# A change to a kernel

A Trainium2 kernel in Tile for eight cores. Each change is traced through the code before it is run; then its result is given, and at the end why.

## The inputs

From the reference program:

~~~python
kernel_name = 'mk_hybrid_d1_jaxref_r4_33d7ad'
~~~

The reference program's inputs, by name, type and shape, before any split over the cores:

~~~text
L0_attn_a_x: bfloat16 [8, 1024, 256]
L0_attn_a_wq: bfloat16 [256, 256]
L0_attn_a_bq: bfloat16 [256]
L0_attn_a_wk: bfloat16 [256, 256]
L0_attn_a_bk: bfloat16 [256]
L0_attn_a_wv: bfloat16 [256, 256]
L0_attn_a_bv: bfloat16 [256]
L0_attn_a_wo: bfloat16 [256, 256]
L0_attn_a_bo: bfloat16 [256]
L0_attn_a_w3d: bfloat16 [3, 256]
L0_attn_a_b3d: bfloat16 [3]
L0_attn_b_Wkqv: bfloat16 [16, 256, 48]
L0_attn_b_bkqv: bfloat16 [16, 48]
L0_ffn_W_r: bfloat16 [256, 256]
L0_ffn_W_k: bfloat16 [256, 256]
L0_ffn_W_v: bfloat16 [256, 256]
L0_ffn_mu_r: bfloat16 [256]
L0_ffn_mu_k: bfloat16 [256]
~~~

## The kernel

This version passes the check below.

~~~python
import concourse.bass as bass
import concourse.tile as tile
from concourse import mybir
F = mybir.ActivationFunctionType
A = mybir.AluOpType
AX = mybir.AxisListType
f32 = mybir.dt.float32
bf = mybir.dt.bfloat16
GROUPS = [list(range(8))]
EPS = 1e-5
def input_shard_spec():
    return {"L0_attn_a_x": (("core_a", "core_b", "hbm"), None, None)}
class K:
    def __init__(self, tc, ins, outs):
        self.tc, self.nc, self.ins, self.outs = tc, tc.nc, ins, outs
    def dep(self, later, earlier, why="order"):
        self.tc.add_manual_dep(
            later.ins, earlier.ins.name,
            mybir.DependencyInfo(mybir.DependencyClass.NoSync, mybir.DependencyReason.DATA),
            reason=why)
    def cp(self, eng, out, in_):
        return self.nc.scalar.copy(out, in_) if eng == "a" else self.nc.vector.tensor_copy(out, in_)
    def load(self):
        nc, c, ins = self.nc, self.c, self.ins
        x = ins["L0_attn_a_x"].rearrange("o (t p) d -> p (o t) d", p=128)
        self.x1 = c.tile([128, 8, 256], bf, name="x1")
        for b in range(4):
            nc.sync.dma_start(out=self.x1[:, 2 * b:2 * b + 2, :], in_=x[:, 2 * b:2 * b + 2, :])
        self.w3 = c.tile([3, 256], bf, name="w3")
        nc.scalar.dma_start(out=self.w3[:], in_=ins["L0_attn_a_w3d"][:, :])
        self.nat, self.cols = {}, {}
        def nat(n, key):
            t = c.tile([128, 2, 256], bf, name="nat_" + n)
            nc.scalar.dma_start(out=t[:], in_=ins[key].rearrange("(c p) d -> p c d", p=128))
            self.nat[n] = t
        def col(n, key):
            t = c.tile([128, 2], bf, name="col_" + n)
            nc.sync.dma_start(out=t[:], in_=ins[key].rearrange("(c p) -> p c", p=128))
            self.cols[n] = t
        nat("wo", "L0_attn_a_wo")
        nat("wv", "L0_attn_a_wv")
        col("bv", "L0_attn_a_bv")
        self.bo = c.tile([1, 256], bf, name="bo")
        nc.sync.dma_start(out=self.bo[:], in_=ins["L0_attn_a_bo"].rearrange("(o d) -> o d", o=1))
        col("muk", "L0_ffn_mu_k")
        col("mur", "L0_ffn_mu_r")
        nat("wk", "L0_ffn_W_k")
        nat("wr", "L0_ffn_W_r")
        nat("wz", "L0_ffn_W_v")
        self.bk = c.tile([1, 16, 48], bf, name="bk")
        nc.sync.dma_start(out=self.bk[:], in_=ins["L0_attn_b_bkqv"].rearrange("(o h) f -> o h f", o=1))
        self.wq_nat = c.tile([128, 2, 16, 48], bf, name="wq_nat")
        wsrc = ins["L0_attn_b_Wkqv"].rearrange("h (c p) f -> p c h f", p=128)
        for cc in range(2):
            nc.sync.dma_start(out=self.wq_nat[:, cc], in_=wsrc[:, cc])
    def consts(self):
        nc, c = self.nc, self.c
        nc.scalar.preload_act_table_set("sqrt_and_others")
        idt = c.tile([128, 128], bf, name="idt")
        nc.vector.memset(idt[:], 1.0)
        nc.gpsimd.affine_select(idt[:], idt[:], pattern=[[1, 128]], compare_op=A.is_equal, fill=0.0,
                                base=0, channel_multiplier=-1)
        self.idt = idt
        self.mhalf = c.tile([128, 8], f32, name="mhalf")
        nc.vector.memset(self.mhalf[:], -0.5)
        self.RQ = c.tile([128, 8, 18], bf, name="RQ")
        self.RK = c.tile([128, 8, 18], bf, name="RK")
        nc.vector.memset(self.RQ[:], 1.0)
        nc.vector.memset(self.RK[:], 1.0)
        self.Vp = c.tile([128, 8, 257], bf, name="Vp")
        nc.vector.memset(self.Vp[:, :, 256:257], 1.0)
    def consts_late(self):
        nc, c = self.nc, self.c
        self.e0 = c.tile([128, 128], bf, name="e0")
        nc.gpsimd.memset(self.e0[:], 0.0)
        nc.gpsimd.memset(self.e0[0:1, :], 1.0)
        self.xnT = []
        for l in range(2):
            t = c.tile([128, 2, 1026], bf, name=f"xnT_f{l}")
            nc.gpsimd.memset(t[:, :, 0:2], 0.0)
            self.xnT.append(t)
        self.V = c.tile([128, 8, 16, 17], bf, name="V")
        nc.gpsimd.memset(self.V[:, :, :, 16:17], 1.0)
    def transposed(self, name):
        nc = self.nc
        src = self.nat[name]
        p = self.pm.tile([128, 2, 256], bf, tag="m", name="wT_ps")
        for dc in range(2):
            for cc in range(2):
                nc.tensor.transpose(p[:, cc, dc * 128:dc * 128 + 128], src[:, dc, cc * 128:cc * 128 + 128], self.idt[:])
        return p
    def weights_a(self):
        nc, c = self.nc, self.c
        p = self.pm.tile([128, 2, 4], bf, tag="m", name="w3_ps")
        for cc in range(2):
            nc.tensor.transpose(p[:, cc, 0:3], self.w3[:, cc * 128:cc * 128 + 128], self.idt[0:3, 0:3])
        self.w3T = c.tile([128, 2, 3], bf, name="w3T")
        nc.vector.tensor_copy(self.w3T[:], p[:, :, 0:3])
    def weights_vo1(self):
        nc, c = self.nc, self.c
        p = self.transposed("wo")
        self.woT = c.tile([128, 2, 256], bf, name="woT")
        nc.scalar.copy(self.woT[:], p[:])
    def weights_vo2(self):
        nc, c = self.nc, self.c
        woT = self.woT
        p = self.pm.tile([128, 2, 256], f32, tag="m", name="wvo_ps")
        for cc in range(2):
            for ec in range(2):
                nc.tensor.matmul(p[:, cc, :], lhsT=self.nat["wv"][:, ec, cc * 128:cc * 128 + 128], rhs=woT[:, ec, :],
                                 start=ec == 0, stop=ec == 1)
        self.wvo = c.tile([128, 2, 256], bf, name="wvo")
        nc.scalar.copy(self.wvo[:], p[:])
        pb = self.pm.tile([1, 256], f32, tag="m", name="ba_ps")
        for ec in range(2):
            nc.tensor.matmul(pb[:], lhsT=self.cols["bv"][:, ec:ec + 1], rhs=woT[:, ec, :], start=ec == 0, stop=False)
        nc.tensor.matmul(pb[:], lhsT=self.idt[0:1, 0:1], rhs=self.bo[:], start=False, stop=True)
        self.ba = c.tile([128, 256], bf, name="ba")
        nc.gpsimd.memset(self.ba[:], 0.0)
        nc.scalar.copy(self.ba[0:1, :], pb[:])
    def weights_ffn1(self, k):
        nc, c = self.nc, self.c
        n, mu = (("wk", "muk"), ("wr", "mur"))[k]
        m32 = c.tile([128, 2, 2], f32, name="mu_" + n)
        nc.gpsimd.tensor_copy(m32[:, 0, :], self.cols[mu][:])
        nc.gpsimd.tensor_scalar(m32[:, 1, :], self.cols[mu][:], -1.0, 1.0, A.mult, A.add)
        p = self.transposed(n)
        w = c.tile([128, 2, 2, 256], bf, name="fw_" + n)
        for s in range(2):
            for cc in range(2):
                nc.scalar.activation(w[:, s, cc, :], p[:, cc, :], F.Copy, scale=m32[:, s, cc:cc + 1])
        self.fw[n] = w
    def weights_ffn2(self):
        nc, c = self.nc, self.c
        p = self.transposed("wz")
        w = c.tile([128, 2, 256], bf, name="fw_wz")
        nc.scalar.activation(w[:], p[:], F.Copy, scale=0.5)
        self.fw["wz"] = w
    def weights_qkv(self):
        nc, c = self.nc, self.c
        self.wv_ = c.tile([128, 3, 2, 256], bf, name="wkqv")
        for f in range(3):
            for cc in range(2):
                nc.gpsimd.tensor_copy(self.wv_[:, f, cc].rearrange("p (h f) -> p h f", f=16),
                                      self.wq_nat[:, cc, :, 16 * f:16 * f + 16])
        self.bV = c.tile([128, 256], bf, name="bV")
        nc.gpsimd.memset(self.bV[:], 0.0)
        nc.gpsimd.tensor_copy(self.bV[0:1].rearrange("p (h f) -> p h f", f=16), self.bk[:, :, 32:48])
        bq = c.tile([1, 256], bf, name="bq")
        nc.gpsimd.tensor_copy(bq[:].rearrange("p (h f) -> p h f", f=16), self.bk[:, :, 16:32])
        ind = c.tile([128, 8], bf, name="ind")
        nc.gpsimd.memset(ind[:], 0.25)
        nc.gpsimd.affine_select(ind[:], ind[:], pattern=[[-16, 8]], compare_op=A.is_ge, fill=0.0, base=0,
                                channel_multiplier=1)
        nc.gpsimd.affine_select(ind[:], ind[:], pattern=[[16, 8]], compare_op=A.is_ge, fill=0.0, base=15,
                                channel_multiplier=-1)
        self.mq = c.tile([128, 2], f32, name="mq")
        nc.vector.reduce_sum(self.mq[:], ind[:].rearrange("p (r e) -> p e r", e=2), axis=AX.X)
        pb = self.pm.tile([128, 2], f32, tag="m", name="bq_ps")
        for g in range(2):
            nc.tensor.matmul(pb[:, g:g + 1], lhsT=bq[:, 128 * g:128 * g + 128], rhs=self.e0[0:1, 0:1], start=True, stop=True)
        self.bQ = c.tile([128, 2, 2], f32, name="bQ")
        nc.vector.tensor_tensor(self.bQ[:], pb[:, :, None].broadcast_to([128, 2, 2]),
                                self.mq[:, None, :].broadcast_to([128, 2, 2]), A.mult)
    def stats(self, x, nt, tag=""):
        nc, w = self.nc, self.w
        st = w.tile([128, 2, 6], f32, tag="st" + tag, name="st")
        mv = w.tile([128, 2, 2], f32, tag="mv" + tag, name="mv")
        rs = w.tile([128, 2], f32, tag="rs" + tag, name="rs")
        ve = w.tile([128, 2], f32, tag="ve" + tag, name="ve")
        for t in range(nt):
            nc.vector.bn_stats(st[:, t, :], x[t])
        for t in range(nt):
            nc.vector.bn_aggr(mv[:, t, :], st[:, t, :])
        nc.vector.tensor_scalar(ve[:, 0:nt], mv[:, 0:nt, 1], EPS, None, A.add)
        nc.gpsimd.tensor_tensor(rs[:, 0:nt], ve[:, 0:nt], self.mhalf[:, 0:nt], A.pow)
        return mv, rs
    def normT(self, x, nt, dst, ms, evac="d", tag="m"):
        nc, w = self.nc, self.w
        mv, rs = ms
        p = self.pm.tile([128, 2, 256], bf, tag="m", name="lnT_ps")
        for t in range(nt):
            xn = w.tile([128, 256], bf, tag="xn", name="xn")
            nc.vector.tensor_scalar(xn[:], x[t], mv[:, t, 0:1], rs[:, t:t + 1], A.subtract, A.mult)
            for cc in range(2):
                nc.tensor.transpose(p[:, cc, t * 128:t * 128 + 128], xn[:, cc * 128:cc * 128 + 128], self.idt[:])
        self.cp(evac, dst, p[:, :, 0:nt * 128])
    def ln(self, x, nt, dst, evac="d"):
        self.normT(x, nt, dst, self.stats(x, nt), evac)
    def pos(self):
        nc, w = self.nc, self.w
        nt = 8
        p = self.pm.tile([128, nt, 3], f32, tag="m", name="pos_ps")
        for t in range(nt):
            for cc in range(2):
                a = 128 * t
                nc.tensor.matmul(p[:, t, :], lhsT=self.aT[:, cc, a:a + 128], rhs=self.w3T[:, cc], start=cc == 0, stop=cc == 1)
        Q, R = self.RQ, self.RK
        Qv = Q[:, :, 0:12].rearrange("p t (a b j) -> p t a b j", a=2, b=2)
        Rv = R[:, :, 0:12].rearrange("p t (a b j) -> p t b a j", a=2, b=2)
        pb = p[:, :, None, :].broadcast_to([128, nt, 2, 3])
        pt = w.tile([128, nt, 3], f32, tag="ptl", name="ptl")
        pq = w.tile([128, nt, 3], f32, tag="pq", name="pq")
        sv = w.tile([128, nt, 1], f32, tag="sv", name="sv")
        sr = w.tile([128, nt, 1], f32, tag="sr", name="sr")
        nc.vector.tensor_copy(Qv[:, :, 0], pb)
        nc.vector.tensor_tensor(Qv[:, :, 1], pb, Qv[:, :, 0], A.subtract)
        nc.vector.tensor_tensor(pt[:], Qv[:, :, 0, 0], Qv[:, :, 1, 0], A.add)
        nc.vector.tensor_scalar(Rv[:, :, 0], Qv[:, :, 0], -2.0, None, A.mult)
        nc.vector.tensor_tensor(pq[:], pt[:], pt[:], A.mult)
        nc.vector.tensor_scalar(Rv[:, :, 1], Qv[:, :, 1], -2.0, None, A.mult)
        nc.vector.reduce_sum(sv[:], pq[:], axis=AX.X)
        nc.vector.tensor_copy(Q[:, :, 12:13], sv[:])
        nc.vector.tensor_tensor(sr[:], sv[:], Q[:, :, 12:13], A.subtract)
        nc.vector.tensor_copy(Q[:, :, 13:14], sr[:])
        nc.vector.tensor_tensor(Q[:, :, 14:15], sr[:], Q[:, :, 13:14], A.subtract)
        nc.vector.tensor_copy(R[:, :, 15:18], Q[:, :, 12:15])
    def posT(self, b):
        nc = self.nc
        ps = self.pm.tile([18, 2, 256], bf, tag="m", name="posT_ps")
        for t in range(2):
            i = 2 * b + t
            nc.tensor.transpose(ps[:, 0, 128 * t:128 * t + 128], self.RQ[:, i], self.idt[:])
            nc.tensor.transpose(ps[:, 1, 128 * t:128 * t + 128], self.RK[:, i], self.idt[:])
        self.cp("d" if b % 2 == 0 else "a", self.RT[:, :, 256 * b:256 * b + 256], ps[:])
    def g_vproj(self, b, e):
        nc = self.nc
        p = self.pm.tile([128, 2, 256], f32, tag="m", name="vp_ps")
        for t in range(2):
            for cc in range(2):
                nc.tensor.matmul(p[:, t, :], lhsT=self.aT[:, cc, 256 * b + 128 * t:256 * b + 128 * t + 128],
                                 rhs=self.wvo[:, cc, :], start=cc == 0, stop=False)
            nc.tensor.matmul(p[:, t, :], lhsT=self.e0[:], rhs=self.ba[:], start=False, stop=True)
            yield 768, 0
        self.cp(e, self.Vp[:, 2 * b:2 * b + 2, 0:256], p[:])
    def dist(self, b):
        nc, w = self.nc, self.w
        n = 512 * b + 384
        d = self.c.tile([128, n], f32, name=f"dist{b}")
        out = []
        blocks = [(j, 256 * b, 256, 256 * j) for j in range(2 * b + 1)] + [(2 * b + 1, 256 * b + 128, 128, 256 * (2 * b + 1))]
        for lo in range(0, n, 1024):
            hi = min(n, lo + 1024)
            s = self.ps.tile([128, 1024], f32, tag="s", name="sq_ps")
            for (j, q0, nq, off) in blocks:
                if lo <= off < hi:
                    nc.tensor.matmul(s[:, off - lo:off - lo + nq], lhsT=self.RT[:, 1, 128 * j:128 * j + 128],
                                     rhs=self.RT[:, 0, q0:q0 + nq], start=True, stop=True)
            nc.vector.tensor_scalar(d[:, lo:hi], s[:, 0:hi - lo], 0.0, None, A.max)
            out.append(nc.scalar.activation(d[:, lo:hi], d[:, lo:hi], F.Sqrt))
        self.d[b] = d
        return out
    def expa(self, b):
        nc = self.nc
        n = 512 * b + 384
        P = self.c.tile([128, n], bf, name=f"Pa{b}")
        out = [nc.scalar.activation(P[:], self.d[b][:], F.Exp, scale=-0.25)]
        for t in range(2):
            off = 256 * (2 * b) if t == 0 else 256 * (2 * b + 1)
            nc.gpsimd.affine_select(P[:, off:off + 128], P[:, off:off + 128], pattern=[[1, 128]], compare_op=A.is_ge,
                                    fill=0.0, base=0, channel_multiplier=-1)
        self.Pa[b] = P
        return out
    def g_ava(self, b):
        nc, w = self.nc, self.w
        P = self.Pa[b]
        mvs = self.lnbufs(2)
        for t in range(2):
            i = 2 * b + t
            o = self.pm.tile([128, 257], f32, tag="m", name="oa_ps")
            for j in range(i + 1):
                off = 256 * j + 128 * t if j <= 2 * b else 256 * j
                nc.tensor.matmul(o[:], lhsT=P[:, off:off + 128], rhs=self.Vp[:, j, :], start=j == 0, stop=j == i)
                if j % 3 == 2 and j < i:
                    yield 768, 0
            yield 257 * (i % 3 + 1), 0
            rd = w.tile([128, 1], f32, tag="rd", name="rd")
            nc.vector.reciprocal(rd[:], o[:, 256:257])
            nc.vector.scalar_tensor_tensor(self.x2[:, i, :], o[:, 0:256], rd[:], self.x1[:, i, :], A.mult, A.add)
    def lnbufs(self, nt):
        return None
    def g_ln(self, x, nt, dst, e):
        ms = self.stats(x, nt)
        yield 0, 2600 if nt == 2 else 1900
        nc, w = self.nc, self.w
        mv, rs = ms
        p = self.pm.tile([128, 2, 256], bf, tag="m", name="lnT_ps")
        xns = []
        for t in range(nt):
            xn = w.tile([128, 256], bf, tag="xn", name="xn")
            nc.vector.tensor_scalar(xn[:], x[t], mv[:, t, 0:1], rs[:, t:t + 1], A.subtract, A.mult)
            xns.append(xn)
        yield 0, 300
        for t in range(nt):
            for cc in range(2):
                nc.tensor.transpose(p[:, cc, t * 128:t * 128 + 128], xns[t][:, cc * 128:cc * 128 + 128], self.idt[:])
        yield 256 * nt, 0
        self.cp(e, dst, p[:, :, 0:nt * 128])
        yield 0, 700
    def g_ffn(self, l, xin, xout, i0, nt, e):
        nc, w = self.nc, self.w
        T = self.xnT[l]
        n = nt * 128
        t0 = 2 + 128 * i0
        yield from self.g_ln([xin[:, i0 + t, :] for t in range(nt)], nt, T[:, :, t0:t0 + n], e)
        pk = self.pm.tile([128, 2, 256], f32, tag="m", name="k_ps")
        q = 0
        for m in range(2):
            for s in range(2):
                for cc in range(2):
                    nc.tensor.matmul(pk[:, m, 0:n], lhsT=self.fw["wk"][:, s, cc, 128 * m:128 * m + 128],
                                     rhs=T[:, cc, t0 - s:t0 - s + n], start=(s == 0 and cc == 0), stop=(s == 1 and cc == 1))
                    q += n
                    if q >= 768:
                        yield q, 0
                        q = 0
        kr = w.tile([128, 2, n], bf, tag="kr", name="kr")
        if e == "a":
            nc.scalar.activation(kr[:], pk[:, :, 0:n], F.Relu)
        else:
            nc.vector.tensor_scalar(kr[:], pk[:, :, 0:n], 0.0, None, A.max)
        k2 = w.tile([128, 2, n], bf, tag="k2", name="k2")
        nc.vector.tensor_tensor(k2[:], kr[:], kr[:], A.mult)
        pr = self.pm.tile([128, 2, 256], f32, tag="m", name="r_ps")
        for t in range(nt):
            for s in range(2):
                for cc in range(2):
                    a = t0 - s + 128 * t
                    nc.tensor.matmul(pr[:, t, :], lhsT=T[:, cc, a:a + 128], rhs=self.fw["wr"][:, s, cc, :],
                                     start=(s == 0 and cc == 0), stop=(s == 1 and cc == 1))
                    q += 256
                    if q >= 768:
                        yield q, 0
                        q = 0
        if q:
            yield q, 0
        th = w.tile([128, nt, 256], bf, tag="th", name="th")
        act = nc.scalar.activation(th[:], pr[:, 0:nt, :], F.Tanh, scale=0.5)
        if l == 0:
            self.later.append(act)
        pv = self.pm.tile([128, 2, 256], f32, tag="m", name="v_ps")
        for t in range(nt):
            for m in range(2):
                nc.tensor.matmul(pv[:, t, :], lhsT=k2[:, m, 128 * t:128 * t + 128], rhs=self.fw["wz"][:, m, :],
                                 start=m == 0, stop=m == 1)
            yield 512, 0
        u = w.tile([128, nt, 256], bf, tag="u", name="u")
        nc.vector.scalar_tensor_tensor(u[:], th[:], 1.0, pv[:, 0:nt, :], A.add, A.mult)
        nc.vector.tensor_tensor(xout, u[:], xin[:, i0:i0 + nt, :], A.add)
    def g_qkv(self, b, e):
        nc = self.nc
        sl = slice(256 * b, 256 * b + 256)
        yield from self.g_ln([self.x3[:, 2 * b + t, :] for t in range(2)], 2, self.bT[:, :, sl], e)
        wk, wq, wv = self.wv_[:, 0], self.wv_[:, 1], self.wv_[:, 2]
        pq = self.pm.tile([128, 2, 256], f32, tag="m", name="qq_ps")
        for g in range(2):
            for cc in range(2):
                nc.tensor.matmul(pq[:, g, :], lhsT=wq[:, cc, 128 * g:128 * g + 128], rhs=self.bT[:, cc, sl],
                                 start=cc == 0, stop=cc == 1)
            yield 512, 0
        for g in range(2):
            for h in range(2):
                if e == "a" and g == 1:
                    nc.scalar.activation(self.QT[:, g, h, sl], pq[:, g, :], F.Identity, bias=self.bQ[:, g, h:h + 1],
                                         scale=self.mq[:, h:h + 1])
                else:
                    nc.vector.tensor_scalar(self.QT[:, g, h, sl], pq[:, g, :], self.mq[:, h:h + 1], self.bQ[:, g, h:h + 1],
                                            A.mult, A.add)
        pk = self.pm.tile([128, 2, 256], f32, tag="m", name="kk_ps")
        for g in range(2):
            for cc in range(2):
                nc.tensor.matmul(pk[:, g, :], lhsT=wk[:, cc, 128 * g:128 * g + 128], rhs=self.bT[:, cc, sl],
                                 start=cc == 0, stop=cc == 1)
            yield 512, 0
        self.cp(e, self.KT[:, :, sl], pk[:])
        p = self.pm.tile([128, 2, 256], f32, tag="m", name="vv_ps")
        for t in range(2):
            for cc in range(2):
                a = 256 * b + 128 * t
                nc.tensor.matmul(p[:, t, :], lhsT=self.bT[:, cc, a:a + 128], rhs=wv[:, cc, :], start=cc == 0, stop=False)
            nc.tensor.matmul(p[:, t, :], lhsT=self.e0[:], rhs=self.bV[:], start=False, stop=True)
            yield 768, 0
        self.cp(e, self.V[:, 2 * b:2 * b + 2, :, 0:16], p[:].rearrange("p t (h f) -> p t h f", f=16))
        yield 0, 600
    def g_layer1(self, b, e):
        yield from self.g_vproj(b, e)
        self.later.extend(self.expa(b))
        yield 0, 1200 + 400 * b
        yield from self.g_ava(b)
        yield from self.g_ffn(0, self.x2, self.x3[:, 2 * b:2 * b + 2, :], 2 * b, 2, e)
        yield from self.g_qkv(b, e)
        self.done.add(b)
    def steps(self):
        out = []
        for i in range(8):
            for P in range(2):
                for jj in range(i + 1):
                    out.append((i, i if jj == 0 else jj - 1, P))
        return out
    def score(self, st):
        i, j, P = st
        qs, ks = slice(128 * i, 128 * i + 128), slice(128 * j, 128 * j + 128)
        s = self.ps.tile([128, 2, 2, 256], f32, tag="s", name="s_ps")
        for g in range(2):
            for r in range(2):
                rg = 2 * P + r
                rows = slice(32 * rg, 32 * rg + 32)
                self.nc.tensor.matmul(s[:, r, g, :], lhsT=self.KT[rows, g, ks], rhs=self.QT[rows, g, :, qs],
                                      start=True, stop=True, tile_position=(32 * rg, 0))
        return s
    def expb(self, st, s):
        i, j, P = st
        nc = self.nc
        p = self.pp.tile([128, 8, 128], bf, tag="p", name="p")
        nc.scalar.activation(p[:].rearrange("p h q -> p (h q)"), s[:].rearrange("p r g n -> p (r g n)"), F.Exp)
        if j == i:
            nc.gpsimd.affine_select(p[:], p[:], pattern=[[0, 8], [1, 128]], compare_op=A.is_ge, fill=0.0, base=0,
                                    channel_multiplier=-1)
        return p
    def avb(self, st, p):
        i, j, P = st
        nc, w = self.nc, self.w
        if self.avcnt.get(i, 0) == 0:
            self.av = self.pa.tile([128, 16, 17], f32, tag="av", name="av")
        n = self.avcnt.get(i, 0)
        self.avcnt[i] = n + 1
        total = 2 * (i + 1)
        av = self.av
        for r in range(2):
            for g in range(2):
                for e in range(2):
                    h = 8 * g + 2 * (2 * P + r) + e
                    q = 4 * r + 2 * g + e
                    nc.tensor.matmul(av[:, h, :], lhsT=p[:, q, :], rhs=self.V[:, j, h, :],
                                     start=n == 0 and q == 0, stop=n == total - 1 and q == 7, skip_group_check=True)
        if n == total - 1:
            rd = w.tile([128, 16], f32, tag="rdb", name="rdb")
            nc.vector.reciprocal(rd[:], av[:, :, 16])
            o = w.tile([128, 256], bf, tag="ob", name="ob")
            nc.vector.tensor_tensor(o[:].rearrange("p (h f) -> p h f", f=16), av[:, :, 0:16],
                                    rd[:, :, None].broadcast_to([128, 16, 16]), A.mult)
            nc.vector.tensor_tensor(self.x4[:, i, :], o[:], self.x3[:, i, :], A.add)
            self.tiles_done.add(i)
    def g_out(self, cc, k, i0, nt):
        yield from self.g_ffn(1, self.x4, self.x5[k][:], i0, nt, "d")
        self.gather(cc, k, i0, nt)
    def dummy(self, n):
        if self.fill is None:
            self.fill = self.pa.tile([128, 512], f32, tag="av", name="fill")
        for _ in range(n):
            self.nc.tensor.matmul(self.fill[:], lhsT=self.idt[:], rhs=self.x1[:, 0:2, :], start=True, stop=True)
    def main(self, cc):
        self.done, self.tiles_done, self.avcnt, self.fill = set(), set(), {}, None
        steps = self.steps()
        RATE = 0.52
        pe = act = 0.0
        work = [[self.g_layer1(b, "a" if b < 2 else "d"), 0.0, b] for b in range(4)]
        outs = list(enumerate(self.chunks))
        pend = []
        free = [0.0, 0.0]
        nexts = 0
        while work or nexts < len(steps) or pend or outs:
            while outs and all(t in self.tiles_done for t in range(outs[0][1][0], sum(outs[0][1]))):
                k, (i0, nt) = outs.pop(0)
                work.append([self.g_out(cc, k, i0, nt), pe + 1000, 10 + k])
            cand = []
            if nexts < len(steps) and steps[nexts][0] // 2 in self.done:
                cand.append((free[0], 0, None))
            if pend:
                cand.append((min(x[0] for x in pend), 1, None))
            for it in work[:2 if nexts == 0 else 3]:
                cand.append((it[1], 2 + it[2], it))
            ready = [x for x in cand if x[0] <= pe]
            if not ready:
                t = min(x[0] for x in cand)
                if nexts == 0 and t - pe > 450:
                    self.dummy(1)
                    pe += 266 if pe > 3400 else 430
                else:
                    pe = t
                continue
            _, kind, it = min(ready, key=lambda x: x[1])
            if kind == 0:
                st = steps[nexts]
                nexts += 1
                sc = self.score(st)
                pe += 370
                act = max(act, pe + 150) + 904
                free = [free[1], act + 120]
                p = self.expb(st, sc)
                pend.append([act + (1300 if st[0] == st[1] else 120), st, p])
            elif kind == 1:
                x = min(pend, key=lambda x: x[0])
                pend.remove(x)
                self.avb(x[1], x[2])
                pe += 220
            else:
                try:
                    cols, wait = next(it[0])
                    pe += cols * RATE
                    it[1] = pe + wait
                except StopIteration:
                    work.remove(it)
    def gather(self, cc, idx, i0, nt):
        nc = self.nc
        recv = cc.sems[idx]
        ev = self.every[idx]
        x5 = self.x5[idx]
        inc = cc.remote_dma_broadcast_einops(ev[:], x5[:].rearrange("p t d -> p (t d)"), remote_sem=recv,
                                             repeat="R p f -> S p R f")
        cc.wait_inc(recv, inc, acquire=[ev[:]])
        o = self.outs[0].rearrange("b (t p) d -> p b t d", p=128)
        for t in range(nt):
            nc.sync.dma_start(out=o[:, :, i0 + t, :], in_=ev[:, :, 256 * t:256 * t + 256])
    def run(self):
        tc, nc = self.tc, self.nc
        with tc.tile_pool(name="c", bufs=1) as self.c, tc.tile_pool(name="w", bufs=3) as self.w, \
                tc.tile_pool(name="pp", bufs=4) as self.pp, \
                tc.tile_pool(name="ps", bufs=2, space=bass.MemoryType.PSUM) as self.ps, \
                tc.tile_pool(name="pa", bufs=1, space=bass.MemoryType.PSUM) as self.pa, \
                tc.tile_pool(name="pm", bufs=3, space=bass.MemoryType.PSUM) as self.pm:
            c = self.c
            self.load()
            self.consts()
            self.aT = c.tile([128, 2, 1024], bf, name="aT")
            self.bT = c.tile([128, 2, 1024], bf, name="bT")
            self.RT = c.tile([18, 2, 1024], bf, name="RT")
            self.x2 = c.tile([128, 8, 256], bf, name="x2")
            self.x3 = c.tile([128, 8, 256], bf, name="x3")
            self.x4 = c.tile([128, 8, 256], bf, name="x4")
            self.KT = c.tile([128, 2, 1024], bf, name="KT")
            self.QT = c.tile([128, 2, 2, 1024], bf, name="QT")
            self.d, self.Pa, self.fw = {}, {}, {}
            self.chunks = chunks = [(0, 2), (2, 2), (4, 2), (6, 1), (7, 1)]
            self.x5 = [c.tile([128, nt, 256], bf, name=f"x5_{k}") for k, (_, nt) in enumerate(chunks)]
            self.every = [c.tile([128, 8, nt * 256], bf, name=f"every{k}") for k, (_, nt) in enumerate(chunks)]
            sqs = []
            xs = [[self.x1[:, 2 * b + t, :] for t in range(2)] for b in range(4)]
            aTs = [self.aT[:, :, 256 * b:256 * b + 256] for b in range(4)]
            with tc.manual_schedule():
                self.weights_a()
                ms = [self.stats(xs[b], 2, tag="a") for b in range(2)]
                self.weights_vo1()
                self.normT(xs[0], 2, aTs[0], ms[0], "a")
                ms.append(self.stats(xs[2], 2, tag="a"))
                self.weights_vo2()
                self.normT(xs[1], 2, aTs[1], ms[1], "a")
                ms.append(self.stats(xs[3], 2, tag="a"))
                self.consts_late()
                self.normT(xs[2], 2, aTs[2], ms[2], "a")
                self.weights_ffn1(0)
                self.normT(xs[3], 2, aTs[3], ms[3], "d")
                self.pos()
                self.weights_ffn1(1)
                self.weights_ffn2()
                for b in range(4):
                    self.posT(b)
                for b in range(4):
                    sqs += self.dist(b)
                    if b == 1:
                        self.weights_qkv()
            self.later = []
            E = mybir.EngineType
            with tc.collective(replica_groups=GROUPS, shared_outs=[e[:] for e in self.every], sems=len(chunks)) as cc:
                with tc.manual_schedule(engines={E.PE, E.Activation}):
                    self.main(cc)
                for t in self.later:
                    for q in sqs:
                        self.dep(t, q)
def kernel(tc, ins, outs):
    K(tc, ins, outs).run()
~~~

## The check

Each version is built for the chip and then run in the instruction-level simulator with its race detector on. The run must end, and the outputs must be finite and agree with the reference within bounds. A version can fail by a data race, a semaphore race, a deadlock, NaN or inf, wrong values, a read of memory that it has not written, or a refusal by the build. The simulator fills memory that was never written with NaN and refuses most reads of bytes that still belong to an earlier tile. Tile gives a tile its slot at its first write; tiles of one tag take their slots in the order in which the code first writes them, while other ready work may be reordered; a deadlock over slots is found when the kernel is built.

## Change 1, to the kernel above

~~~diff
--- before.py
+++ after.py
@@ -233,6 +233,7 @@
             nc.tensor.matmul(p[:, t, :], lhsT=self.e0[:], rhs=self.ba[:], start=False, stop=True)
             yield 768, 0
         self.cp(e, self.Vp[:, 2 * b:2 * b + 2, 0:256], p[:])
+        self.E(e, 598, 478)
     def dist(self, b):
         nc, w = self.nc, self.w
         n = 512 * b + 384
@@ -241,7 +242,7 @@
         blocks = [(j, 256 * b, 256, 256 * j) for j in range(2 * b + 1)] + [(2 * b + 1, 256 * b + 128, 128, 256 * (2 * b + 1))]
         for lo in range(0, n, 1024):
             hi = min(n, lo + 1024)
-            s = self.ps.tile([128, 1024], f32, tag="s", name="sq_ps")
+            s = self.ps.tile([128, 1024], f32, tag="sc", name="sq_ps")
             for (j, q0, nq, off) in blocks:
                 if lo <= off < hi:
                     nc.tensor.matmul(s[:, off - lo:off - lo + nq], lhsT=self.RT[:, 1, 128 * j:128 * j + 128],
@@ -264,7 +265,6 @@
     def g_ava(self, b):
         nc, w = self.nc, self.w
         P = self.Pa[b]
-        mvs = self.lnbufs(2)
         for t in range(2):
             i = 2 * b + t
             o = self.pm.tile([128, 257], f32, tag="m", name="oa_ps")
@@ -277,11 +277,18 @@
             rd = w.tile([128, 1], f32, tag="rd", name="rd")
             nc.vector.reciprocal(rd[:], o[:, 256:257])
             nc.vector.scalar_tensor_tensor(self.x2[:, i, :], o[:, 0:256], rd[:], self.x1[:, i, :], A.mult, A.add)
-    def lnbufs(self, nt):
-        return None
+            self.D(620)
+    def D(self, ns, after=0.0):
+        self.tD = max(self.tD, self.pe + 100, after) + ns + 50
+        return self.tD
+    def C(self, ns, after=0.0):
+        self.tA = max(self.tA, self.pe + 120, after) + ns
+        return self.tA
+    def E(self, eng, d, a):
+        return (self.C(a) if eng == "a" else self.D(d)) + 120
     def g_ln(self, x, nt, dst, e):
         ms = self.stats(x, nt)
-        yield 0, 2600 if nt == 2 else 1900
+        yield 0, self.D(480 * nt + 200) + 600 + 160 * nt
         nc, w = self.nc, self.w
         mv, rs = ms
         p = self.pm.tile([128, 2, 256], bf, tag="m", name="lnT_ps")
@@ -290,13 +297,13 @@
             xn = w.tile([128, 256], bf, tag="xn", name="xn")
             nc.vector.tensor_scalar(xn[:], x[t], mv[:, t, 0:1], rs[:, t:t + 1], A.subtract, A.mult)
             xns.append(xn)
-        yield 0, 300
+        yield 0, self.D(256 * nt) + 100
         for t in range(nt):
             for cc in range(2):
                 nc.tensor.transpose(p[:, cc, t * 128:t * 128 + 128], xns[t][:, cc * 128:cc * 128 + 128], self.idt[:])
         yield 256 * nt, 0
         self.cp(e, dst, p[:, :, 0:nt * 128])
-        yield 0, 700
+        yield 0, self.E(e, 198 + 66 * nt, 478)
     def g_ffn(self, l, xin, xout, i0, nt, e):
         nc, w = self.nc, self.w
         T = self.xnT[l]
@@ -321,6 +328,7 @@
             nc.vector.tensor_scalar(kr[:], pk[:, :, 0:n], 0.0, None, A.max)
         k2 = w.tile([128, 2, n], bf, tag="k2", name="k2")
         nc.vector.tensor_tensor(k2[:], kr[:], kr[:], A.mult)
+        rk = self.D(335, self.E(e, 598, 478)) + 100
         pr = self.pm.tile([128, 2, 256], f32, tag="m", name="r_ps")
         for t in range(nt):
             for s in range(2):
@@ -332,12 +340,13 @@
                     if q >= 768:
                         yield q, 0
                         q = 0
-        if q:
-            yield q, 0
+        yield q, 0
         th = w.tile([128, nt, 256], bf, tag="th", name="th")
         act = nc.scalar.activation(th[:], pr[:, 0:nt, :], F.Tanh, scale=0.5)
         if l == 0:
             self.later.append(act)
+        rt = self.C(478)
+        yield 0, rk
         pv = self.pm.tile([128, 2, 256], f32, tag="m", name="v_ps")
         for t in range(nt):
             for m in range(2):
@@ -347,6 +356,7 @@
         u = w.tile([128, nt, 256], bf, tag="u", name="u")
         nc.vector.scalar_tensor_tensor(u[:], th[:], 1.0, pv[:, 0:nt, :], A.add, A.mult)
         nc.vector.tensor_tensor(xout, u[:], xin[:, i0:i0 + nt, :], A.add)
+        self.D(300 * nt + 168 * nt + 100, rt + 100)
     def g_qkv(self, b, e):
         nc = self.nc
         sl = slice(256 * b, 256 * b + 256)
@@ -366,6 +376,9 @@
                 else:
                     nc.vector.tensor_scalar(self.QT[:, g, h, sl], pq[:, g, :], self.mq[:, h:h + 1], self.bQ[:, g, h:h + 1],
                                             A.mult, A.add)
+        rq = self.D(1808 if e == "d" else 904)
+        if e == "a":
+            rq = max(rq, self.C(902))
         pk = self.pm.tile([128, 2, 256], f32, tag="m", name="kk_ps")
         for g in range(2):
             for cc in range(2):
@@ -373,6 +386,7 @@
                                  start=cc == 0, stop=cc == 1)
             yield 512, 0
         self.cp(e, self.KT[:, :, sl], pk[:])
+        rq = max(rq, self.E(e, 598, 478))
         p = self.pm.tile([128, 2, 256], f32, tag="m", name="vv_ps")
         for t in range(2):
             for cc in range(2):
@@ -381,11 +395,11 @@
             nc.tensor.matmul(p[:, t, :], lhsT=self.e0[:], rhs=self.bV[:], start=False, stop=True)
             yield 768, 0
         self.cp(e, self.V[:, 2 * b:2 * b + 2, :, 0:16], p[:].rearrange("p t (h f) -> p t h f", f=16))
-        yield 0, 600
+        yield 0, max(rq, self.E(e, 598, 478)) + 100
     def g_layer1(self, b, e):
         yield from self.g_vproj(b, e)
         self.later.extend(self.expa(b))
-        yield 0, 1200 + 400 * b
+        yield 0, self.C(430 * (b + 1)) + 850
         yield from self.g_ava(b)
         yield from self.g_ffn(0, self.x2, self.x3[:, 2 * b:2 * b + 2, :], 2 * b, 2, e)
         yield from self.g_qkv(b, e)
@@ -397,10 +411,12 @@
                 for jj in range(i + 1):
                     out.append((i, i if jj == 0 else jj - 1, P))
         return out
-    def score(self, st):
+    def score(self, st, extra):
         i, j, P = st
         qs, ks = slice(128 * i, 128 * i + 128), slice(128 * j, 128 * j + 128)
-        s = self.ps.tile([128, 2, 2, 256], f32, tag="s", name="s_ps")
+        s = self.ps.tile([128, 2, 2, 256], f32, tag="sc", name="s_ps")
+        for _ in range(extra):
+            self.dummy(s[:, 0, 0, :])
         for g in range(2):
             for r in range(2):
                 rg = 2 * P + r
@@ -440,29 +456,41 @@
             nc.vector.tensor_tensor(o[:].rearrange("p (h f) -> p h f", f=16), av[:, :, 0:16],
                                     rd[:, :, None].broadcast_to([128, 16, 16]), A.mult)
             nc.vector.tensor_tensor(self.x4[:, i, :], o[:], self.x3[:, i, :], A.add)
+            self.D(1000)
             self.tiles_done.add(i)
     def g_out(self, cc, k, i0, nt):
         yield from self.g_ffn(1, self.x4, self.x5[k][:], i0, nt, "d")
         self.gather(cc, k, i0, nt)
-    def dummy(self, n):
-        if self.fill is None:
-            self.fill = self.pa.tile([128, 512], f32, tag="av", name="fill")
-        for _ in range(n):
-            self.nc.tensor.matmul(self.fill[:], lhsT=self.idt[:], rhs=self.x1[:, 0:2, :], start=True, stop=True)
+    def run_pe(self, cols, count, ns=0.0):
+        t0 = self.pe
+        self.hist = [x for x in self.hist if x[0] > t0 - 3413]
+        warm = sum(x[1] for x in self.hist) >= 3100
+        self.pe += cols * (0.52 if warm else 0.84) + ns * (0.62 if warm else 1.0)
+        self.hist.append((self.pe, count))
+    def count(self):
+        return sum(x[1] for x in self.hist if x[0] > self.pe - 3413)
+    def dummy(self, out=None):
+        if out is None:
+            if self.fill is None:
+                self.fill = self.ps.tile([128, 256], f32, tag="sc", name="fill")
+            out = self.fill[:]
+        self.nc.tensor.matmul(out, lhsT=self.idt[:], rhs=self.x1[:, 0, :], start=True, stop=True)
+        self.run_pe(256, 256)
     def main(self, cc):
         self.done, self.tiles_done, self.avcnt, self.fill = set(), set(), {}, None
         steps = self.steps()
-        RATE = 0.52
-        pe = act = 0.0
+        self.pe = self.tA = self.tD = 0.0
+        self.hist = []
         work = [[self.g_layer1(b, "a" if b < 2 else "d"), 0.0, b] for b in range(4)]
         outs = list(enumerate(self.chunks))
         pend = []
         free = [0.0, 0.0]
         nexts = 0
+        self.log = []
         while work or nexts < len(steps) or pend or outs:
             while outs and all(t in self.tiles_done for t in range(outs[0][1][0], sum(outs[0][1]))):
                 k, (i0, nt) = outs.pop(0)
-                work.append([self.g_out(cc, k, i0, nt), pe + 1000, 10 + k])
+                work.append([self.g_out(cc, k, i0, nt), self.pe, 10 + k])
             cand = []
             if nexts < len(steps) and steps[nexts][0] // 2 in self.done:
                 cand.append((free[0], 0, None))
@@ -470,37 +498,41 @@
                 cand.append((min(x[0] for x in pend), 1, None))
             for it in work[:2 if nexts == 0 else 3]:
                 cand.append((it[1], 2 + it[2], it))
-            ready = [x for x in cand if x[0] <= pe]
+            ready = [x for x in cand if x[0] <= self.pe]
             if not ready:
                 t = min(x[0] for x in cand)
-                if nexts == 0 and t - pe > 450:
-                    self.dummy(1)
-                    pe += 266 if pe > 3400 else 430
+                if nexts == 0 and t - self.pe > 120 and self.count() < 3900:
+                    self.dummy()
                 else:
-                    pe = t
+                    self.pe = t
                 continue
             _, kind, it = min(ready, key=lambda x: x[1])
             if kind == 0:
                 st = steps[nexts]
                 nexts += 1
-                sc = self.score(st)
-                pe += 370
-                act = max(act, pe + 150) + 904
-                free = [free[1], act + 120]
+                extra = 0
+                if work and free[0] > self.tA - 1100:
+                    extra = 2 if self.count() < 2700 else 1 if self.count() < 3500 else 0
+                sc = self.score(st, extra)
+                self.run_pe(0, 256, 535)
+                self.tA = max(self.tA, self.pe + 150) + 904
+                free = [free[1], self.tA + 120]
                 p = self.expb(st, sc)
-                pend.append([act + (1300 if st[0] == st[1] else 120), st, p])
+                pend.append([self.tA + (1300 if st[0] == st[1] else 120), st, p])
             elif kind == 1:
                 x = min(pend, key=lambda x: x[0])
                 pend.remove(x)
                 self.avb(x[1], x[2])
-                pe += 220
+                self.run_pe(0, 136, 312)
             else:
                 try:
-                    cols, wait = next(it[0])
-                    pe += cols * RATE
-                    it[1] = pe + wait
+                    cols, after = next(it[0])
+                    if cols:
+                        self.run_pe(cols, cols)
+                    it[1] = after
                 except StopIteration:
                     work.remove(it)
+        print("model end", self.pe)
     def gather(self, cc, idx, i0, nt):
         nc = self.nc
         recv = cc.sems[idx]
~~~

### Trace

1. Hunks in order.
 - `g_vproj`: `self.E(e, 598, 478)`, bookkeeping only.
 - `dist` and `score`: PSUM tag `"s"` becomes `"sc"` in pool `ps`.
 - `g_ava`: call and definition of `lnbufs` go; `D`, `C`, `E` arrive, altering `self.tD` and `self.tA`.
 - `g_ln`, `g_ffn`, `g_qkv`, `g_layer1`: the second yielded value becomes an absolute time. `g_ffn` yields `q` unconditionally and gains `yield 0, rk` between `th` and the `pv` matmuls.
 - `score(st, extra)`: up to two dummy matmuls into `s[:, 0, 0, :]`.
 - `avb`: `self.D(1000)`.
 - `dummy`: `fill` moves from `pa` tag `av` to `ps` tag `sc`, and shrinks to [128, 256].
 - `main`: new PE clock, candidate times, `print`.

2. Names. `self.pe`, `self.tA`, `self.tD` and `self.hist` are set at the top of `main`. Every caller of `D`, `C`, `E` and `run_pe` is `main` itself or a generator body or helper that `main` runs; `stats`, `normT`, `posT`, `dist` and `weights_*` call none. `self.C`, `self.D`, `self.E` differ in case from `self.c` and `self.d`, and `E = mybir.EngineType` in `run` is a local. The only caller of `lnbufs` goes with it. No name is left undefined.

3. PSUM space. `sc` tile: 1024 × 4 = 4096 bytes = 2 banks, two slots = 4 banks. `av`: 16·17·4 = 1088 bytes = 1 bank. `m`: 3 banks. Total 8. `fill` is 1024 bytes inside a two-bank slot. Had one of `dist` or `score` kept `"s"`, four more banks would be needed; both changed, so it fits.

4. Does `fill` in `sc` block the scores? `dist` first-writes 1+1+2+2 = 6 tiles, each evacuated by `nc.vector.tensor_scalar` before `main`. `fill` comes next. Its writes occur only under `nexts == 0`, so the last precedes score 0 in PE order. Score 0 takes the other slot, score 1 the released one. All accesses to `fill` are earlier on the same in-order PE, so no wait points forward. `av` keeps its single slot to itself.

5. Dummy operands: `lhsT=self.idt[:]` [128,128] bf, `rhs=self.x1[:, 0, :]` [128,256] bf, out [128,256] fp32. In `s` [128,2,2,256], `s[:, 0, 0, :]` is the first 1 KiB of the first bank. `x1` and `idt` were written before `main`. Legal.

6. Do the dummies spoil a score? The real matmul for r=0, g=0 writes the same 256 columns with `start=True`, overwriting them. The dummy's own start clears bits only before any real score is in that tile. The following g=1 start in that bank clears bits, not data, and nothing accumulates there. The score is intact.

7. Could a full-height dummy and a row tile at `(32 * rg, 0)` collide in one bank? The Trainium skill's PSUM page names different row tiles of one tiling mode as the colliding case. Here K=128 occupies all four row groups, so the next matmul needs rows the dummy is streaming through; the TensorE page says MATMULs start and complete in program order. Existing real writes keep r=0 and r=1 in different banks. Within one score tile, no printed line makes two disjoint row tiles write one bank.

8. Time semantics. `it[1] = after`; `yield 768, 0` now means ready at 0, so at once. All waiting yields were changed to absolute values. `if q:` removed: a yield with 0 columns skips `run_pe`. The `while` always has a candidate or a pending item, and `self.pe = t` advances to the smallest; dummies raise `pe` too. It terminates.

9. Does reordering deadlock `m` (3 slots)? At each yield a generator holds at most one tile whose reader is not emitted: `pk` is read by `kr` before `pr` is written, `pr` by `th` before the new yield, `pq` by the `QT` writes before `pk`. At most three generators are active (`work[:2 if nexts == 0 else 3]`). A new first write therefore always finds a slot whose readers are earlier in code.

10. `w` tags: `k2` and `th` now live over the new yield, one per generator, three slots. `mv` and `rs`: one each. But `xn`: two per generator across `yield 0, self.D(256 * nt) + 100`, with three slots. Question: can a later writer's transposes be emitted first on PE? That would close a cycle. It needs a higher-numbered generator to write `xn`, then a lower-numbered one, and the lower to be picked first.

11. Running the model. b0's vproj ends at pe 1290, next ready 3168; b1's vproj ends 2580, ready 4888. b0's ava leaves tD 4742, stats 5952, `xn` ready 6872. b1's stats give tD 8502, `xn` ready 9422. b0 writes `xn` at 6872, tD 9064, transposes at 9164, before b1 writes at about 9430. b1's transposes run near 13800, while b0 waits for its second LN until about 17180. b0's second `xn` is transposed near 18200, b1's is ready to be written near 21320. No inversion.

12. Middle: b2, b3 and out0. b2's stats precede b3's, and `D` serialises them, so readiness follows write order. The estimate gives the order b2, b3, out0, with b2 transposed before out0 writes and b3 before or near then. out0 can starve behind b3's FFN, but b3 next writes `xn` only after `u` and stats, `D(1036)`, `D(1160)` and 920 more, over 3000 ns in which PE is free for out0. b2 against b3 has the same gap. Later outs have one LN each, in index order. The inversion is not met in this estimate, though it is not excluded by a hard rule.

13. `p` (4 slots) and `av`. Scores are spaced by `free` at tA+120, tA growing at least 904 each. At score 4, step 1 (diagonal, T1+1300) may remain: steps 1, 2, 3, 4 are four tiles. After a PE lag a fifth may appear, but its score slot is free and the oldest `avb` follows on PE. Row i's last step is consumed before row i+1's first: step 1 at T1+1300 against step 2 at T2+1300 and step 3 at T3+120. `av` is never swapped early.

14. Data order: V, KT and QT for block b are emitted before `done.add(b)`, x4 before `tiles_done`, so each reader follows its writer in code. Gathers are still emitted in index order through `cc.wait_inc`; out k's lower kind number takes it first.

15. Weighing. Values are untouched; only emission order, filler matmuls and one PSUM tag move. The riskiest new access is the dummy write into `s[:, 0, 0, :]`, closed by the real matmul with `start=True` on the same columns. The remaining doubt is the `xn` slot order, which the serial `D` clock makes unlikely. Forecast: passes.

Verdict before the run: it passes the check (chance of passing: 77 in 100).

### Result

The version passed the check.

## Why change 1 passed

A near version deadlocked:

~~~text
concourse.bass_interp.DeadlockException: Deadlock detected!
Tile av_728 (needed by I-729, InstMatmult from kernel.py::448) is waiting for a slot of tag 'av' (without tag= or offset=, a tile's tag is its name) of pool 'pa' (bufs=1); all of that tag's slots are held by fill_474.
If the tiles on a line above must be live at the same time, raise bufs= for their tag or give some of them another tag.
Core 0, ins I-730, InstMatmult from kernel.py::448 deadlocked waiting for instruction I-729, InstMatmult from kernel.py::448 to start in instruction I-730
[cut]
~~~

From that version to this one (the hunks that bear on the fault; 2 others are left out):

~~~diff
--- before.py
+++ after.py
@@ -412,8 +412,10 @@
                     out.append((i, i if jj == 0 else jj - 1, P))
         return out
-    def score(self, st):
+    def score(self, st, extra):
         i, j, P = st
         qs, ks = slice(128 * i, 128 * i + 128), slice(128 * j, 128 * j + 128)
-        s = self.ps.tile([128, 2, 2, 256], f32, tag="s", name="s_ps")
+        s = self.ps.tile([128, 2, 2, 256], f32, tag="sc", name="s_ps")
+        for _ in range(extra):
+            self.dummy(s[:, 0, 0, :])
         for g in range(2):
             for r in range(2):
@@ -466,8 +468,12 @@
         self.pe += cols * (0.52 if warm else 0.84) + ns * (0.62 if warm else 1.0)
         self.hist.append((self.pe, count))
-    def dummy(self):
-        if self.fill is None:
-            self.fill = self.pd.tile([128, 256], f32, tag="av", name="fill")
-        self.nc.tensor.matmul(self.fill[:], lhsT=self.idt[:], rhs=self.x1[:, 0, :], start=True, stop=True)
+    def count(self):
+        return sum(x[1] for x in self.hist if x[0] > self.pe - 3413)
+    def dummy(self, out=None):
+        if out is None:
+            if self.fill is None:
+                self.fill = self.ps.tile([128, 256], f32, tag="sc", name="fill")
+            out = self.fill[:]
+        self.nc.tensor.matmul(out, lhsT=self.idt[:], rhs=self.x1[:, 0, :], start=True, stop=True)
         self.run_pe(256, 256)
     def main(self, cc):
@@ -496,6 +502,5 @@
             if not ready:
                 t = min(x[0] for x in cand)
-                self.hist = [x for x in self.hist if x[0] > self.pe - 3413]
-                if t - self.pe > 120 and sum(x[1] for x in self.hist) < 3900 and (work or nexts < len(steps) - 4):
+                if nexts == 0 and t - self.pe > 120 and self.count() < 3900:
                     self.dummy()
                 else:
@@ -544,5 +552,4 @@
                 tc.tile_pool(name="pa", bufs=1, space=bass.MemoryType.PSUM) as self.pa, \
                 tc.tile_pool(name="pm", bufs=3, space=bass.MemoryType.PSUM) as self.pm:
-            self.pd = self.pa
             c = self.c
             self.load()
~~~

The place most easily broken is the home of the filler tile. In the near version `dummy` took `self.pd.tile([128, 256], f32, tag="av", name="fill")` with `self.pd = self.pa`, a one-slot tag that `avb` also writes, and the idle branch issued dummies with no `nexts == 0` test. So `self.fill`, cached once, could be written again after later `av` matmuls were already emitted. The message fits: `av_728` waits for the `av` slot of `pa` (`bufs=1`), held by `fill_474`, and I-729 and I-730 come from the same line. `fill` cannot release while a later matmul still writes it, and that matmul sits behind the blocked one on the in-order PE queue. That last link is likely; the message does not name the later filler write.

Two lines remove this. `if nexts == 0 and t - self.pe > 120 and self.count() < 3900:` ends all writes to `fill` before score 0, and `self.ps.tile([128, 256], f32, tag="sc", name="fill")` leaves `av` to the accumulators. Later fillers go into the score tile itself, `self.dummy(s[:, 0, 0, :])`, where the real matmul with `start=True` then overwrites those columns.

The deciding rule, that a slot is freed only after all accesses of its tile, comes from the message together with the code. The passing kernel before the change kept `fill` in `av` safely, because its dummies also ran only under `nexts == 0`.

On a chip. No chip run of this version is shown, and a pass in the simulator leaves that open.

The trace in hindsight. The forecast was right. Step 4 decided it: filler writes end before score 0, so no access of `fill` lies behind a tile that waits for its slot; step 6 closes the overwritten score columns. The pass settles the `xn` doubt of steps 10 to 12 for this emission order only; those steps rested on hand-estimated times.

Step 9 holds. At each yield a generator has at most one written `m` tile whose reader is not emitted; in `g_ln`, `p` has its first write only after `yield 0, self.D(256 * nt) + 100`. In `g_ffn`, `q` carried over is harmless too. `work[:2 if nexts == 0 else 3]` keeps at most three generators started and unfinished, so at a first write the other two hold at most two of the three slots.

To carry over. When a cached scratch tile shares a tag with working tiles, check that its last write is emitted before any tile that needs its slot, on the same in-order engine.
